# A change to a kernel

A Trainium2 kernel in Tile for eight cores. Each change is traced through the code before it is run; then its result is given, and at the end why.

## The reference

~~~python
import numpy as np
import jax
import jax.numpy as jnp
def _softmax(x, axis=-1):
    return jax.nn.softmax(x, axis=axis)
def _gelu(x):
    return jax.nn.gelu(x, approximate=True)
def _silu(x):
    return jax.nn.silu(x)
def _sigmoid(x):
    return jax.nn.sigmoid(x)
def _layernorm(x, axis=-1, eps=1e-05):
    m = jnp.mean(x, axis=axis, keepdims=True)
    v = jnp.var(x, axis=axis, keepdims=True)
    return (x - m) / jnp.sqrt(v + eps)
def _scatter_add(tgt, idx, src, axis=0):
    return tgt.at[idx].add(src)
def _segment_sum(src, seg, n):
    return jax.ops.segment_sum(src, seg, n)
kernel_name = 'mk_flamingo_gated_d1_seqx_r4_0bcec6'
def setup_float32(seed: int=0):
    np.random.seed(seed)
    _w = jnp.asarray
    def _rec_inputs():
        import jax
        import jax.numpy as jnp
        _rk = jax.random.key(0)
        x = -0.000125 + 0.9999 * jax.random.normal(jax.random.fold_in(_rk, 1), (2, 512, 1024), jnp.float32)
        _lenS = 512 - jax.random.randint(jax.random.fold_in(_rk, 7), (2,), 0, max(1, 512 // 4) + 1, jnp.int32)
        _lenS2 = 1024 - jax.random.randint(jax.random.fold_in(_rk, 8), (2,), 0, max(1, 1024 // 4) + 1, jnp.int32)
        _ctx_4096P = jax.random.normal(jax.random.fold_in(_rk, 11), (2, 16, 1024), jnp.float32)
        _ctx_4096c = jax.random.dirichlet(jax.random.fold_in(_rk, 511), 0.3 * jnp.ones((16,), jnp.float32), (2, 1024))
        _ctx_4096t = jnp.einsum('bsk,bkd->bsd', _ctx_4096c, _ctx_4096P)
        _ctx_4096t = _ctx_4096t * jax.lax.rsqrt(jnp.mean(jnp.square(_ctx_4096t)) + 1e-12) * 0.953939
        ctx_4096 = -5.72187e-05 + 0.999849 * (_ctx_4096t + 0.3 * jax.random.normal(jax.random.fold_in(_rk, 611), (2, 1024, 1024), jnp.float32))
        _g = jax.random.normal(jax.random.fold_in(_rk, 9001), (2, 1), jnp.float32)
        _g = jnp.sign(_g) * jnp.maximum(jnp.abs(_g), 1.0) + (_g == 0) * 1.0
        g_xattn = _g[0]
        g_ffn = _g[1]
        return (x, ctx_4096, g_xattn, g_ffn)
    x, ctx_4096, g_xattn, g_ffn = _rec_inputs()
    def _L0_xattn_setup():
        import jax, jax.numpy as jnp
        import numpy as np
        QMIN = 0.0
        QMAX = 255.0
        def fake_quant(x, scale, zp):
            s = scale.reshape(())
            z = zp.reshape(())
            q = jnp.clip(jnp.round(x / s + z), QMIN, QMAX)
            return (q - z) * s
        key = jax.random.key(0)
        k1, k2 = jax.random.split(key)
        B, M, K, N = (4, 512, 1024, 1024)
        x1 = jax.random.normal(k1, (B, M, K), dtype=jnp.float32)
        x2 = jax.random.normal(k2, (B, K, N), dtype=jnp.float32)
        x1_scale = jnp.full((1,), 8.0 / 255.0, dtype=jnp.float32)
        x1_zp = jnp.full((1,), 128.0, dtype=jnp.float32)
        x2_scale = jnp.full((1,), 8.0 / 255.0, dtype=jnp.float32)
        x2_zp = jnp.full((1,), 128.0, dtype=jnp.float32)
        return {'x1': x1, 'x2': x2, 'x1_scale': x1_scale, 'x1_zp': x1_zp, 'x2_scale': x2_scale, 'x2_zp': x2_zp}
    _L0_xattn_all = _L0_xattn_setup()
    _L0_xattn_in = {k: v for k, v in _L0_xattn_all.items() if k in ('x1_scale', 'x1_zp', 'x2_scale', 'x2_zp')}
    del _L0_xattn_all
    def _L0_ffn_setup():
        import jax, jax.numpy as jnp
        import numpy as np
        B, S, D, O, E, R = (4, 512, 1024, 1024, 8, 16)
        SCALING = 32.0 / 16.0
        MAX_THRESHOLD = 0.125
        key = jax.random.key(0)
        ks = jax.random.split(key, 8)
        return {'x': jax.random.normal(ks[0], (B, S, D), jnp.float32), 'W_base': jax.random.normal(ks[1], (O, D), jnp.float32) * (1.0 / np.sqrt(D)), 'b_base': jax.random.normal(ks[2], (O,), jnp.float32) * 0.02, 'W_gate': jax.random.normal(ks[3], (E, D), jnp.float32) * (1.0 / np.sqrt(D)), 'W_thr': jax.random.normal(ks[4], (D,), jnp.float32) * (1.0 / np.sqrt(D)), 'b_thr': jax.random.normal(ks[5], (1,), jnp.float32) * 0.02, 'A_w': jax.random.normal(ks[6], (E, R, D), jnp.float32) * (1.0 / np.sqrt(D)), 'B_w': jax.random.normal(ks[7], (E, O, R), jnp.float32) * (1.0 / np.sqrt(R))}
    _L0_ffn_all = _L0_ffn_setup()
    _L0_ffn_in = {k: v for k, v in _L0_ffn_all.items() if k in ('W_base', 'b_base', 'W_gate', 'W_thr', 'b_thr', 'A_w', 'B_w')}
    del _L0_ffn_all
    return {'x': x, 'ctx_4096': ctx_4096, 'g_xattn': g_xattn, 'g_ffn': g_ffn, 'L0_xattn_x1_scale': _L0_xattn_in['x1_scale'], 'L0_xattn_x1_zp': _L0_xattn_in['x1_zp'], 'L0_xattn_x2_scale': _L0_xattn_in['x2_scale'], 'L0_xattn_x2_zp': _L0_xattn_in['x2_zp'], 'L0_ffn_W_base': _L0_ffn_in['W_base'], 'L0_ffn_b_base': _L0_ffn_in['b_base'], 'L0_ffn_W_gate': _L0_ffn_in['W_gate'], 'L0_ffn_W_thr': _L0_ffn_in['W_thr'], 'L0_ffn_b_thr': _L0_ffn_in['b_thr'], 'L0_ffn_A_w': _L0_ffn_in['A_w'], 'L0_ffn_B_w': _L0_ffn_in['B_w']}
def reference_float32(x, ctx_4096, g_xattn, g_ffn, L0_xattn_x1_scale, L0_xattn_x1_zp, L0_xattn_x2_scale, L0_xattn_x2_zp, L0_ffn_W_base, L0_ffn_b_base, L0_ffn_W_gate, L0_ffn_W_thr, L0_ffn_b_thr, L0_ffn_A_w, L0_ffn_B_w):
    import jax
    import jax.numpy as jnp
    def _L0_xattn_ref(x1, x2, x1_scale, x1_zp, x2_scale, x2_zp):
        import jax, jax.numpy as jnp
        import numpy as np
        QMIN = 0.0
        QMAX = 255.0
        def fake_quant(x, scale, zp):
            s = scale.reshape(())
            z = zp.reshape(())
            q = jnp.clip(jnp.round(x / s + z), QMIN, QMAX)
            return (q - z) * s
        q1 = fake_quant(x1, x1_scale, x1_zp)
        q2 = fake_quant(x2, x2_scale, x2_zp)
        return jnp.matmul(q1, q2)
    def _L0_ffn_ref(x, W_base, b_base, W_gate, W_thr, b_thr, A_w, B_w):
        import jax, jax.numpy as jnp
        import numpy as np
        B, S, D, O, E, R = (4, 512, 1024, 1024, 8, 16)
        SCALING = 32.0 / 16.0
        MAX_THRESHOLD = 0.125
        base = jnp.einsum('bsd,od->bso', x, W_base) + b_base
        xf = x.reshape(-1, D)
        gate = jax.nn.softmax(xf @ W_gate.T, axis=-1)
        thr = jax.nn.sigmoid(xf @ W_thr + b_thr[0]) * MAX_THRESHOLD
        adapted = gate - thr[:, None]
        selected = (adapted >= 0).astype(x.dtype)
        w = adapted * selected
        wsum = jnp.sum(w, axis=-1, keepdims=True)
        wsum = jnp.where(wsum == 0, jnp.ones_like(wsum), wsum)
        w = w / wsum
        h = jnp.einsum('nd,erd->ner', xf, A_w)
        moe = jnp.einsum('ner,ne,eor->no', h, w, B_w) * SCALING
        return base + moe.reshape(base.shape)
    x = x + jnp.tanh(g_xattn[0]) * _L0_xattn_ref(_layernorm(x, axis=-1), ctx_4096, L0_xattn_x1_scale, L0_xattn_x1_zp, L0_xattn_x2_scale, L0_xattn_x2_zp)
    x = x + jnp.tanh(g_ffn[0]) * _L0_ffn_ref(_layernorm(x, axis=-1), L0_ffn_W_base, L0_ffn_b_base, L0_ffn_W_gate, L0_ffn_W_thr, L0_ffn_b_thr, L0_ffn_A_w, L0_ffn_B_w)
    return x
_drawn_inputs = setup_float32
def setup_float32(seed=0):
    import zlib
    import numpy as np
    out = dict(_drawn_inputs(seed))
    spreads = {}
    factors = {'L0_ffn_b_base': 62.626, 'L0_ffn_W_thr': 24.161}
    for name, (base, spread) in spreads.items():
        noise = np.random.default_rng([zlib.crc32(name.encode()), seed]).standard_normal(out[name].shape)
        drawn = base * np.exp(spread * noise) if base else spread * noise
        out[name] = jnp.asarray(drawn.astype(out[name].dtype))
    for name, factor in factors.items():
        out[name] = (out[name] * factor).astype(out[name].dtype)
    return out
def setup_inputs():
    return {k: jnp.asarray(v).astype(jnp.bfloat16) for k, v in setup_float32(0).items()}
def reference(**inputs):
    out = reference_float32(**{k: v.astype(jnp.float32) for k, v in inputs.items()})
    return jax.tree.map(lambda v: v.astype(jnp.bfloat16), out)
~~~

## The kernel

This version passes the check below.

~~~python
from contextlib import ExitStack
import concourse.bass as bass
import concourse.tile as tile
from concourse import mybir
from concourse.masks import make_identity
from concourse.libnrt import (PhysicalAddress, logical_to_physical_core_id, get_dma_mask_from_physical)
F32 = mybir.dt.float32
BF = mybir.dt.bfloat16
U8 = mybir.dt.uint8
ALU = mybir.AluOpType
ACT = mybir.ActivationFunctionType
AX = mybir.AxisListType
ENG = mybir.EngineType
POOL = ENG.Pool
def input_shard_spec():
    return {
        "x": ("core_a", ("core_b", "hbm"), None),
        "ctx_4096": ("core_a", None, "hbm"),
        "L0_ffn_W_base": (("hbm", "core_b"), None),
        "L0_ffn_b_base": ("hbm",),
        "L0_ffn_B_w": (None, "hbm", None),
    }
def peers(arm):
    base = arm.logical - arm.logical % 8
    return arm.logical % 8, [PhysicalAddress.from_phys(logical_to_physical_core_id(base + r, arm.node_id_4))
                             for r in range(8)]
def kernel(tc, ins, outs):
    nc = tc.nc
    V, S, G, T = nc.vector, nc.scalar, nc.gpsimd, nc.tensor
    x, ctx = ins["x"], ins["ctx_4096"]
    W, b = ins["L0_ffn_W_base"], ins["L0_ffn_b_base"]
    Wg, Wt = ins["L0_ffn_W_gate"], ins["L0_ffn_W_thr"]
    A, B = ins["L0_ffn_A_w"], ins["L0_ffn_B_w"]
    out = outs[0]
    D = 1024
    with (
        tc.tile_pool(name="sb", bufs=1) as sb,
        tc.tile_pool(name="ps", bufs=2, space=bass.MemoryType.PSUM) as ps,
        tc.tile_pool(name="pa", bufs=1, space=bass.MemoryType.PSUM) as pa,
    ):
        manual = ExitStack()
        manual.enter_context(tc.manual_schedule(engines={ENG.PE, ENG.DVE, ENG.Activation, ENG.Pool, ENG.SP}))
        def sbt(shape, name, dt=BF):
            return sb.tile(shape, dt, name=name)
        xt = sbt([128, D], "xt")
        scal = sbt([128, 7], "scal")
        ctxt = sbt([128, 8, 512], "ctxt")
        def ld_scal(q, i):
            n = ["L0_xattn_x2_scale", "L0_xattn_x2_zp", "L0_xattn_x1_scale", "L0_xattn_x1_zp",
                 "g_xattn", "g_ffn", "L0_ffn_b_thr"][i]
            q.dma_start(out=scal[:, i:i + 1], in_=ins[n][:].unsqueeze(0).to_broadcast([128, 1]))
        def ld_ctx(k):
            nc.sync.dma_start(out=ctxt[:, 2 * k:2 * k + 2, :],
                              in_=ctx[0, k * 256:(k + 1) * 256, :].rearrange("(c p) d -> p c d", p=128))
        for h in range(2):
            nc.sync.dma_start(out=xt[:, h * 512:(h + 1) * 512], in_=x[0, :, h * 512:(h + 1) * 512])
        ld_ctx(0)
        ld_scal(nc.sync, 2)
        ld_scal(nc.sync, 3)
        for k in range(1, 4):
            ld_ctx(k)
        half = sbt([128, 1], "half", F32)
        V.memset(half[:], -0.5)
        dummy = sbt([128, 1], "dummy", F32)
        S.activation(out=dummy[:], in_=half[:], func=ACT.Tanh)
        apid = nc.scalar.partition_id()
        At = sbt([128, D], "At")
        for h, off in enumerate([(apid % 2) * 512, 512 - (apid % 2) * 512]):
            nc.scalar.dma_start(out=At[:, h * 512:(h + 1) * 512],
                                in_=A[:, :, bass.ds(off, 512)].rearrange("e r d -> (e r) d"))
        pid = nc.sync.partition_id()
        offs = [(pid % 2) * 512, 512 - (pid % 2) * 512]
        Gt = sbt([9, D], "Gt")
        Wn = [sbt([128, 2, 512], f"Wn{h}") for h in range(2)]
        Bt = sbt([128, 8, 64], "Bt")
        row = sbt([2, 512], "row")
        def ld_w(h):
            nc.sync.dma_start(out=Wn[h][:], in_=W[:, bass.ds(offs[h], 512)].rearrange("(c p) d -> p c d", p=128))
        ld_w(0)
        for h in range(2):
            sl, src = slice(h * 512, (h + 1) * 512), bass.ds(offs[h], 512)
            nc.sync.dma_start(out=Gt[0:8, sl], in_=Wg[:, src])
            nc.sync.dma_start(out=Gt[8:9, sl], in_=Wt[src].unsqueeze(0))
        xo = [sbt([128, 512], f"xo{s}") for s in range(2)]
        q1T = [sbt([128, 8, 128], f"q1T{s}") for s in range(2)]
        x1 = [[sbt([128, 4, 128], f"x1_{s}{h}") for h in range(2)] for s in range(2)]
        ev = [[sbt([128, 8, 256], f"ev{s}{f}") for f in range(2)] for s in range(2)]
        WT = [[sbt([128, 4, 256], f"WT{f}{h}") for h in range(2)] for f in range(2)]
        wsb = [sbt([128, 2], f"wsb{f}") for f in range(2)]
        shared = [*WT[0], *WT[1], *wsb, xo[0], xo[1], q1T[1], x1[0][1], x1[1][1], *ev[0], *ev[1]]
        ones = sbt([128, 128], "ones")
        V.memset(ones[:], 1.0)
        zrow = sbt([128, 512], "zrow")
        V.memset(zrow[:], 0.0)
        floor = sbt([128, 9], "floor", F32)
        V.memset(floor[:], 0.0)
        V.memset(floor[:, 8:9], 1e-30)
        vv = [sbt([128, 18], f"vv{s}", F32) for s in range(2)]
        for v in vv:
            V.memset(v[:, 8:9], 0.0)
        AT = sbt([128, 8, 138], "AT")
        V.memset(AT[:, :, 137:138], 1.0 / D)
        onesD = sbt([128, 128], "onesD")
        V.memset(onesD[:], 1.0 / D)
        for i in (0, 1, 4):
            ld_scal(nc.gpsimd, i)
        ident = sbt([128, 128], "ident")
        make_identity(nc, ident[:])
        for i in (5, 6):
            ld_scal(nc.gpsimd, i)
        def bank(name):
            return pa.tile([128, 512], F32, name=name)
        def bank16(name, pool=pa):
            return pool.tile([128, 8, 128], BF, name=name)
        wb = bank("B1")
        def warm(n):
            for _ in range(n):
                T.matmul(wb[:], ones[:], zrow[:], start=True, stop=True)
        with tc.collective(replica_groups=[list(range(8))], shared_outs=[t[:] for t in shared], sems=16) as cc:
            sems = list(cc.sems)
            sx, sq, s10, s11, sw0, sw1, sws = sems[0:7]
            done, done_out = sems[7:9]
            def send(pp, me, dst, out_ap, in_ap, sem, local=None):
                cc.remote_dma(out_ap, in_ap, remote_sem=sem, pid=pp[dst].pnc, routing_id=pp[dst].rid,
                              local_sem=local or done,
                              dma_engine_mask=get_dma_mask_from_physical(pp[me].phys, pp[dst].phys))
            def swap(out_ap, in_ap, sem):
                for arm in tc.SwitchCoreId([POOL], n=512):
                    me, pp = peers(arm)
                    send(pp, me, me ^ 1, out_ap, in_ap, sem)
                cc.wait_inc(sem, 16, acquire=[out_ap])
            sc = sbt([128, 16], "sc", F32)
            u1 = sbt([128, D], "u1", U8)
            q1 = sbt([128, D], "q1")
            u2 = sbt([128, 8, 512], "u2", U8)
            q2 = sbt([128, 8, 512], "q2")
            st = sbt([128, 2, 6], "st", F32)
            mv = sbt([128, 8], "mv", F32)
            def p1(e, k, n=1):
                o, i = u2[:, k:k + n, :], ctxt[:, k:k + n, :]
                if e is S:
                    e.activation(out=o, in_=i, func=ACT.Identity, scale=sc[:, 7:8], bias=sc[:, 1:2])
                else:
                    e.tensor_scalar(out=o, in0=i, scalar1=sc[:, 7:8], scalar2=sc[:, 1:2], op0=ALU.mult, op1=ALU.add)
            def p2(e, k, n=1):
                o, i = q2[:, k:k + n, :], u2[:, k:k + n, :]
                if e is S:
                    e.activation(out=o, in_=i, func=ACT.Identity, bias=sc[:, 13:14])
                elif e is G:
                    e.tensor_scalar(out=o, in0=i, scalar1=1.0, scalar2=sc[:, 13:14], op0=ALU.mult, op1=ALU.add)
                else:
                    e.tensor_scalar(out=o, in0=i, scalar1=sc[:, 1:2], scalar2=None, op0=ALU.subtract)
            warm(15)
            for h in range(2):
                V.bn_stats(out=st[:, h, :], in_=xt[:, h * 512:(h + 1) * 512])
            V.bn_aggr(out=mv[:, 0:2], in_=st[:].rearrange("p a b -> p (a b)"))
            V.tensor_scalar_add(out=mv[:, 2:3], in0=mv[:, 1:2], scalar1=1e-5)
            G.tensor_tensor(out=mv[:, 3:4], in0=mv[:, 2:3], in1=half[:], op=ALU.pow)
            V.tensor_copy(out=sc[:, 0:2], in_=scal[:, 0:2])
            V.reciprocal(out=sc[:, 7:8], in_=sc[:, 0:1])
            V.tensor_copy(out=sc[:, 2:4], in_=scal[:, 2:4])
            V.tensor_scalar(out=sc[:, 13:14], in0=sc[:, 1:2], scalar1=-1.0, scalar2=None, op0=ALU.mult)
            V.reciprocal(out=sc[:, 4:5], in_=sc[:, 2:3])
            S.activation(out=sc[:, 9:10], in_=scal[:, 4:5], func=ACT.Tanh)
            p1(S, 0)
            p1(G, 1)
            p2(G, 1)
            V.tensor_tensor(out=mv[:, 4:5], in0=mv[:, 3:4], in1=sc[:, 4:5], op=ALU.mult)
            V.scalar_tensor_tensor(out=mv[:, 6:7], in0=mv[:, 0:1], scalar=mv[:, 4:5], in1=sc[:, 3:4],
                                   op0=ALU.mult, op1=ALU.subtract, reverse1=True)
            V.scalar_tensor_tensor(out=sc[:, 11:12], in0=sc[:, 2:3], scalar=sc[:, 0:1], in1=sc[:, 9:10],
                                   op0=ALU.mult, op1=ALU.mult)
            V.tensor_scalar(out=u1[:, 0:512], in0=xt[:, 0:512], scalar1=mv[:, 4:5], scalar2=mv[:, 6:7],
                            op0=ALU.mult, op1=ALU.add)
            S.activation(out=u1[:, 512:], in_=xt[:, 512:], func=ACT.Identity, scale=mv[:, 4:5], bias=mv[:, 6:7])
            p2(S, 0)
            for arm in tc.SwitchCoreId([POOL], n=512):
                me, pp = peers(arm)
                h = me % 2
                send(pp, me, me ^ 1, xo[1][:], xt[:, (1 - h) * 512:(2 - h) * 512], sx)
                send(pp, me, me, xo[0][:], xt[:, h * 512:(h + 1) * 512], sx)
            cc.wait_inc(sx, 32, acquire=[xo[0][:], xo[1][:]])
            p1(G, 2)
            p1(S, 4, 2)
            P = [[bank(f"{n}{i}") for i in range(2)] for n in "AB"]
            begun = {}
            def mm1(s, k, last=False):
                for m in range(4):
                    l = xo[s][:, m * 128:(m + 1) * 128] if k is None else q2[:, k, m * 128:(m + 1) * 128]
                    r = ident[:] if k is None else q1T[s][:, k, :]
                    T.matmul(P[s][m // 2][:, (m % 2) * 128:(m % 2 + 1) * 128], l, r, start=(s, m // 2) not in begun,
                             stop=last, skip_group_check=True)
                    begun[s, m // 2] = True
            def put_x1(s):
                own, sq_ = [t[:].rearrange("p a b -> p (a b)") for t in (x1[s][0], sqv[s][0])]
                V.tensor_copy(out=own[:, 0:256], in_=P[s][0][:, 0:256])
                S.activation(out=own[:, 256:], in_=P[s][1][:, 0:256], func=ACT.Copy)
                V.tensor_tensor(out=sq_[:, 0:256], in0=own[:, 0:256], in1=own[:, 0:256], op=ALU.mult)
                S.activation(out=sq_[:, 256:], in_=P[s][1][:, 0:256], func=ACT.Square)
            def tps(t, src, n):
                for j in range(8):
                    T.transpose(t[:, j, 0:n], src[:, j * 128:(j + 1) * 128], ident[0:n, 0:n])
            tq = []
            for h in range(2):
                sl = slice(h * 512, (h + 1) * 512)
                V.tensor_scalar(out=q1[:, sl], in0=u1[:, sl], scalar1=sc[:, 3:4], scalar2=sc[:, 11:12],
                                op0=ALU.subtract, op1=ALU.mult)
                t = bank16("tp", ps)
                tq.append(t)
                for j in range(4):
                    T.transpose(t[:, j, :], q1[:, (4 * h + j) * 128:(4 * h + j + 1) * 128], ident[:])
            tA = bank16("HG0")
            tps(tA, At, 128)
            for h in range(2):
                V.tensor_copy(out=q1T[0][:, 4 * h:4 * h + 4, :], in_=tq[h][:, 0:4, :])
            swap(q1T[1][:], q1T[0][:], sq)
            G.memset(Wn[1][0:1, 0, 0:1], 0.0)
            G.memset(Bt[0:1, 0, 0:1], 0.0)
            ld_w(1)
            nc.sync.dma_start(out=Bt[:], in_=B[:, :, :].rearrange("e (p c) r -> p e (c r)", c=4))
            nc.sync.dma_start(out=row[1:2, :], in_=b[:].unsqueeze(0))
            p1(S, 6)
            p2(S, 6)
            p1(G, 3)
            p2(G, 3)
            p2(V, 2)
            p1(V, 7)
            p2(V, 4)
            p2(V, 5)
            p2(V, 7)
            S.activation(out=AT[:, :, 0:128], in_=tA[:], func=ACT.Copy)
            WM = [sbt([128, 4, 256], f"WM{h}") for h in range(2)]
            wsp = [sbt([128, 2], f"wsp{h}", F32) for h in range(2)]
            wsm = sbt([128, 2], "wsm")
            junk = sbt([128, 512], "junk")
            def share(outs_, in_ap, sem):
                for arm in tc.SwitchCoreId([POOL], n=512):
                    me, pp = peers(arm)
                    o = outs_[(me // 2) % 2]
                    cc.remote_dma_fused([bass.RemoteDMATransfer(
                        dma_engine_mask=0xffff, srcs=[in_ap],
                        dsts=[bass.Dst(o, rid=pp[r].rid, pnc=pp[r].pnc, write_sem=sem.sem) for r in (me, me ^ 2)])],
                        local_sem=done)
                cc.wait_inc(sem, 32, acquire=list(outs_))
            def w_weights(h):
                w_transposes(h)
                share([WT[0][h][:], WT[1][h][:]], WM[h][:], [sw0, sw1][h])
            def w_transposes(h):
                t = ps.tile([128, 4, 2, 128], BF, name="tp")
                for kk in range(4):
                    for c in range(2):
                        T.transpose(t[:, kk, c, :], Wn[h][:, c, kk * 128:(kk + 1) * 128], ident[:])
                S.activation(out=WM[h][:].rearrange("p a b -> p (a b)"), in_=t[:].rearrange("p a b c -> p (a b c)"),
                             func=ACT.Copy)
            sqv = [[sbt([128, 4, 128], f"sqv{s}{h}") for h in range(2)] for s in range(2)]
            Bc = sbt([128, 4, 8, 16], "Bc")
            for k in (1, 0, 2, None):
                mm1(0, k)
            w_weights(0)
            for k in (4, 6, 5, 7):
                mm1(0, k)
            mm1(0, 3, last=True)
            tG = bank16("HG1")
            tps(tG, Gt, 9)
            put_x1(0)
            V.tensor_copy(out=AT[:, :, 128:136], in_=tG[:, :, 0:8])
            V.tensor_scalar(out=AT[:, :, 136:137], in0=tG[:, :, 8:9], scalar1=0.5, scalar2=None, op0=ALU.mult)
            swap(x1[1][1][:], x1[0][0][:], s11)
            ts1 = sbt([128, 4, 138], "ts1")
            ts2 = sbt([128, 2, 138], "ts2")
            G.tensor_copy(out=Bc[:], in_=Bt[:].rearrange("p e (c r) -> p c e r", c=4))
            G.tensor_tensor(out=ts1[:], in0=AT[:, 0:4, :], in1=AT[:, 4:8, :], op=ALU.add)
            G.tensor_tensor(out=ts2[:], in0=ts1[:, 0:2, :], in1=ts1[:, 2:4, :], op=ALU.add)
            for k in (None, 0, 1, 2, 3, 4, 5, 6):
                mm1(1, k)
            mm1(1, 7, last=True)
            S.activation(out=sc[:, 10:11], in_=scal[:, 5:6], func=ACT.Tanh)
            for c in range(2):
                S.activation(out=junk[:], in_=Wn[0][:, c, :], func=ACT.Copy, accum_out=wsp[0][:, c:c + 1])
            V.tensor_scalar(out=sc[:, 12:13], in0=scal[:, 6:7], scalar1=0.5, scalar2=None, op0=ALU.mult)
            V.reduce_sum(out=wsp[1][:], in_=Wn[1][:], axis=AX.X)
            V.tensor_add(out=wsm[:], in0=wsp[0][:], in1=wsp[1][:])
            V.tensor_tensor(out=sqv[1][1][:], in0=x1[1][1][:], in1=x1[1][1][:], op=ALU.mult)
            put_x1(1)
            swap(x1[0][1][:], x1[1][0][:], s10)
            share([wsb[0][:], wsb[1][:]], wsm[:], sws)
            HG = [None, None]
            def hg(s, h, first):
                if first:
                    HG[s] = bank(f"HG{s}")
                for k in range(4 * h, 4 * h + 4):
                    T.matmul(HG[s][:, 0:138], x1[s][h][:, k % 4, :], AT[:, k, :], start=(first and k % 4 == 0),
                             stop=(not first and k % 4 == 3), skip_group_check=True)
            def sumsq(s):
                for k in range(8):
                    T.matmul(HG[s][:, 138:139], sqv[s][k // 4][:, k % 4, :], onesD[:, 0:1], start=False,
                             stop=(k == 7), skip_group_check=True)
            Y = {}
            def yw(s, f, lo=0, hi=8):
                if lo == 0:
                    Y[s, f] = bank({(1, 0): "A0", (1, 1): "B0", (0, 0): "B1", (0, 1): "A1"}[s, f])
                for k in range(lo, hi):
                    T.matmul(Y[s, f][:, 0:256], x1[s][k // 4][:, k % 4, :], WT[f][k // 4][:, k % 4, :],
                             start=(k == 0), stop=False, skip_group_check=True)
            R = [sbt([128, 512], f"R{s}") for s in range(2)]
            def resid(s):
                t = bank16(["HG1", "A1"][s])
                for m in range(4):
                    T.transpose(t[:, m, :], x1[s][0][:, m, :], ident[:])
                return t[:, 0:4, :].rearrange("p m d -> p (m d)")
            gv = [sbt([128, 16], f"gv{s}", F32) for s in range(2)]
            diag = [sbt([128, 128], f"diag{s}") for s in range(2)]
            hc = [sbt([128, 138], f"hc{s}", F32) for s in range(2)]
            hw = [sbt([128, 128], f"hw{s}") for s in range(2)]
            hwT = [sbt([128, 128], f"hwT{s}") for s in range(2)]
            ms = [sbt([128, 2], f"ms{s}") for s in range(2)]
            msT = [sbt([2, 128], f"msT{s}") for s in range(2)]
            def stats(s):
                g, H = gv[s], HG[s]
                yield V.tensor_scalar(out=g[:, 0:1], in0=H[:, 137:138], scalar1=-1.0, scalar2=None, op0=ALU.mult)
                yield V.scalar_tensor_tensor(out=g[:, 2:3], in0=g[:, 0:1], scalar=g[:, 0:1], in1=H[:, 138:139],
                                             op0=ALU.mult, op1=ALU.subtract, reverse1=True)
                yield V.tensor_scalar(out=g[:, 2:3], in0=g[:, 2:3], scalar1=0.0, scalar2=1e-5, op0=ALU.max, op1=ALU.add)
                G.tensor_tensor(out=g[:, 3:4], in0=g[:, 2:3], in1=half[:], op=ALU.pow)
                yield V.scalar_tensor_tensor(out=hc[s][:], in0=sA[:], scalar=g[:, 0:1], in1=H[:, 0:138],
                                             op0=ALU.mult, op1=ALU.add)
                yield V.reduce_max(out=g[:, 4:5], in_=hc[s][:, 128:136], axis=AX.X)
                yield V.tensor_scalar(out=hc[s][:, 128:136], in0=hc[s][:, 128:136], scalar1=g[:, 4:5], scalar2=None,
                                      op0=ALU.subtract)
                yield V.tensor_copy(out=ms[s][:, 0:1], in_=g[:, 0:1])
            def gate(s):
                g, v = gv[s], vv[s]
                S.activation(out=g[:, 7:8], in_=hc[s][:, 136:137], func=ACT.Tanh, scale=g[:, 3:4], bias=sc[:, 12:13])
                S.activation(out=v[:, 0:8], in_=hc[s][:, 128:136], func=ACT.Exp, scale=g[:, 3:4],
                             accum_out=g[:, 6:7])
                yield V.tensor_tensor(out=ms[s][:, 1:2], in0=g[:, 2:3], in1=g[:, 3:4], op=ALU.mult)
                yield V.tensor_scalar(out=g[:, 7:8], in0=g[:, 7:8], scalar1=0.0625, scalar2=0.0625,
                                      op0=ALU.mult, op1=ALU.add)
                yield V.tensor_tensor(out=g[:, 7:8], in0=g[:, 7:8], in1=g[:, 6:7], op=ALU.mult)
                yield V.scalar_tensor_tensor(out=v[:, 9:18], in0=v[:, 0:9], scalar=g[:, 7:8], in1=floor[:],
                                             op0=ALU.subtract, op1=ALU.max, accum_out=g[:, 8:9])
                yield V.reciprocal(out=g[:, 9:10], in_=g[:, 8:9])
                yield V.tensor_tensor(out=hw[s][:].rearrange("p (e r) -> p e r", e=8),
                                      in0=hc[s][:, 0:128].rearrange("p (e r) -> p e r", e=8),
                                      in1=v[:, 9:17].unsqueeze(2).to_broadcast([128, 8, 16]), op=ALU.mult)
                yield V.tensor_scalar(out=diag[s][:], in0=ident[:], scalar1=g[:, 9:10], scalar2=None, op0=ALU.mult)
                yield V.tensor_tensor(out=g[:, 12:13], in0=sc[:, 10:11], in1=g[:, 3:4], op=ALU.mult)
            def take(gen, n):
                for _ in range(n):
                    next(gen, None)
            def run(*gens):
                gens = list(gens)
                while gens:
                    for one in list(gens):
                        if next(one, None) is None:
                            gens.remove(one)
            def ms_rows(s):
                t = bank16("tp", ps)
                T.transpose(t[0:2, 0, :], ms[s][:], ident[:])
                S.activation(out=msT[s][:], in_=t[0:2, 0, :], func=ACT.Copy)
            def hw_rows(s):
                t = ps.tile([128, 512], F32, name="tp")
                T.matmul(t[:, 0:128], hw[s][:], diag[s][:], start=True, stop=True)
                V.tensor_copy(out=hwT[s][:], in_=t[:, 0:128])
            BT = sbt([128, 128, 4], "BT")
            BTf = BT[:].rearrange("p o c -> p (o c)")
            def means(s, f):
                sl = slice(f * 256, (f + 1) * 256)
                T.matmul(Y[s, f][:, 0:256], msT[s][:], row[:, sl], start=False, stop=False, skip_group_check=True)
            def low_rank(s, f):
                sl = slice(f * 256, (f + 1) * 256)
                T.matmul(Y[s, f][:, 0:256], hwT[s][:], BTf[:, sl], start=False, stop=True, skip_group_check=True)
            def finish(s, f):
                sl = slice(f * 256, (f + 1) * 256)
                e = ev[s][f]
                V.scalar_tensor_tensor(out=e[:, s, :], in0=Y[s, f][:, 0:256], scalar=gv[s][:, 12:13], in1=R[s][:, sl],
                                       op0=ALU.mult, op1=ALU.add)
                first = (s, f) == (1, 0)
                arrive = sems[9:13] if first else [sems[[15, 14, None, 13][2 * s + f]]] * 4
                for arm in tc.SwitchCoreId([POOL], n=512):
                    me, pp = peers(arm)
                    if me == 0:
                        if first:
                            for sem, n, lo in zip(arrive, (16, 32, 16, 16), (0, 2, 4, 6)):
                                cc.wait_inc(sem, n, acquire=[e[:, lo:lo + 2, :] if lo else e[:, 1 ^ s, :]])
                        else:
                            cc.wait_inc(arrive[0], 80, acquire=[e[:, 0:8, :]])
                    else:
                        send(pp, me, 0, e[:, me ^ s, :], e[:, s, :], arrive[me // 2], done_out)
                        if (s, f) == (0, 1):
                            n = get_dma_mask_from_physical(pp[me].phys, pp[0].phys).bit_count()
                            cc.wait_inc(done_out, 4 * n, acquire_for_writing=[ev[i][j][:, i, :] for i in (0, 1) for j in (0, 1)],
                                        block_collective=True)
            sA = sbt([128, 138], "sA", F32)
            w_transposes(1)
            hg(1, 0, True)
            hg(1, 1, False)
            sumsq(1)
            t = bank("A1")
            for k in range(2):
                T.matmul(t[:, 0:138], ones[:], ts2[:, k, :], start=(k == 0), stop=(k == 1))
            S.activation(out=sqv[0][1][:, 0:2, :], in_=x1[0][1][:, 0:2, :], func=ACT.Square)
            st1, st0, gt1, gt0 = stats(1), stats(0), gate(1), gate(0)
            share([WT[0][1][:], WT[1][1][:]], WM[1][:], sw1)
            take(st1, 3)
            V.tensor_copy(out=sA[:], in_=t[:, 0:138])
            run(st1)
            G.tensor_tensor(out=sqv[0][1][:, 2:4, :], in0=x1[0][1][:, 2:4, :], in1=x1[0][1][:, 2:4, :], op=ALU.mult)
            tB = bank16("tp", ps)
            for c in range(4):
                T.transpose(tB[:, c, :], Bc[:, c, :, :].rearrange("p e r -> p (e r)"), ident[:])
            hg(0, 0, True)
            hg(0, 1, False)
            yw(1, 0, 0, 4)
            sumsq(0)
            tr = bank16("B1")
            for i in range(4):
                T.transpose(tr[0:1, i, :], wsb[i // 2][:, i % 2:i % 2 + 1], ident[:])
            r1 = resid(1)
            yw(1, 0, 4, 8)
            take(gt1, 2)
            S.activation(out=row[0:1, :].rearrange("p (c n) -> p c n", c=4), in_=tr[0:1, 0:4, :], func=ACT.Copy)
            S.activation(out=BT[:].rearrange("p o c -> p c o"), in_=tB[:, 0:4, :], func=ACT.Copy, scale=2.0)
            ms_rows(1)
            for one, n in ((st0, 1), (gt1, 1), (st0, 1), (gt1, 1), (st0, 2), (gt1, 3), (st0, 2), (gt1, 1)):
                take(one, n)
            S.activation(out=R[1][:], in_=r1, func=ACT.Copy)
            means(1, 0)
            yw(1, 1, 0, 4)
            hw_rows(1)
            take(gt1, 1)
            run(st0)
            yw(1, 1, 4, 8)
            low_rank(1, 0)
            cc.wait_inc(done, 128, acquire_for_writing=[xt[:], q1T[0][:], x1[0][0][:], x1[1][0][:], WM[0][:], WM[1][:],
                                                        wsm[:]], block_collective=True)
            finish(1, 0)
            means(1, 1)
            low_rank(1, 1)
            finish(1, 1)
            r0 = resid(0)
            next(gt0)
            S.activation(out=R[0][:], in_=r0, func=ACT.Copy)
            yw(0, 0)
            ms_rows(0)
            run(gt0)
            yw(0, 1, 0, 4)
            means(0, 0)
            hw_rows(0)
            yw(0, 1, 4, 8)
            low_rank(0, 0)
            finish(0, 0)
            means(0, 1)
            low_rank(0, 1)
            finish(0, 1)
        manual.close()
        oap = out[:, :, :]
        with tc.If(pid == 0):
            before = []
            for s, f in ((1, 0), (1, 1), (0, 0), (0, 1)):
                step = 131072 - 512 if s else 131072 + 512
                base = oap.offset + s * 512 + f * 256
                if (s, f) == (1, 0):
                    parts = [(base + lo * 131072, step, 2, ev[s][f][:, lo:lo + 2, :]) for lo in (0, 2, 4, 6)]
                else:
                    parts = [(base + i * step, 262144, 4, ev[s][f][:].rearrange("p (j i) c -> p i j c", i=2)[:, i, :, :])
                             for i in (0, 1)]
                for off, stride, n, src in parts:
                    dst = bass.AP(oap.tensor, off, [[1024, 128], [stride, n], [1, 256]])
                    st_ = nc.sync.dma_start(out=dst, in_=src)
                    for other in before:
                        tc.declare_no_dep(st_.ins, other.ins, reason="the regions interleave but are disjoint")
                    before.append(st_)
~~~

## The check

Each version is built for the chip and then run in the instruction-level simulator with its race detector on. The run must end, and the outputs must be finite and agree with the reference within bounds. A version can fail by a data race, a semaphore race, a deadlock, NaN or inf, wrong values, a read of memory that it has not written, or a refusal by the build. The simulator fills memory that was never written with NaN and refuses most reads of bytes that still belong to an earlier tile. Tile gives a tile its slot at its first write; tiles of one tag take their slots in the order in which the code first writes them, while other ready work may be reordered; a deadlock over slots is found when the kernel is built.

## Change 1, to the kernel above

~~~diff
--- before.py
+++ after.py
@@ -1,3 +1,4 @@
+import struct
 from contextlib import ExitStack
 import concourse.bass as bass
 import concourse.tile as tile
@@ -100,8 +101,12 @@
             V.memset(v[:, 8:9], 0.0)
         AT = sbt([128, 8, 138], "AT")
         V.memset(AT[:, :, 137:138], 1.0 / D)
-        onesD = sbt([128, 128], "onesD")
-        V.memset(onesD[:], 1.0 / D)
+        negD = sbt([128, 1], "negD")
+        V.memset(negD[:], -1.0 / D)
+        hi = struct.unpack("f", struct.pack("I", struct.unpack("I", struct.pack("f", 1e-5))[0] & 0xffff0000))[0]
+        eps = sbt([2, 1], "eps")
+        V.memset(eps[:], hi - 1e-5)
+        V.memset(eps[0:1, :], -hi)
         for i in (0, 1, 4):
             ld_scal(nc.gpsimd, i)
         ident = sbt([128, 128], "ident")
@@ -293,8 +298,9 @@
                              stop=(not first and k % 4 == 3), skip_group_check=True)
             def sumsq(s):
                 for k in range(8):
-                    T.matmul(HG[s][:, 138:139], sqv[s][k // 4][:, k % 4, :], onesD[:, 0:1], start=False,
-                             stop=(k == 7), skip_group_check=True)
+                    T.matmul(HG[s][:, 138:139], sqv[s][k // 4][:, k % 4, :], negD[:], start=False,
+                             stop=False, skip_group_check=True)
+                T.matmul(HG[s][:, 138:139], ones[0:2, :], eps[:], start=False, stop=True, skip_group_check=True)
             Y = {}
             def yw(s, f, lo=0, hi=8):
                 if lo == 0:
@@ -317,10 +323,10 @@
             msT = [sbt([2, 128], f"msT{s}") for s in range(2)]
             def stats(s):
                 g, H = gv[s], HG[s]
+                yield V.tensor_scalar(out=g[:, 1:2], in0=H[:, 137:138], scalar1=H[:, 137:138], scalar2=H[:, 138:139],
+                                      op0=ALU.mult, op1=ALU.add)
                 yield V.tensor_scalar(out=g[:, 0:1], in0=H[:, 137:138], scalar1=-1.0, scalar2=None, op0=ALU.mult)
-                yield V.scalar_tensor_tensor(out=g[:, 2:3], in0=g[:, 0:1], scalar=g[:, 0:1], in1=H[:, 138:139],
-                                             op0=ALU.mult, op1=ALU.subtract, reverse1=True)
-                yield V.tensor_scalar(out=g[:, 2:3], in0=g[:, 2:3], scalar1=0.0, scalar2=1e-5, op0=ALU.max, op1=ALU.add)
+                yield V.tensor_scalar(out=g[:, 2:3], in0=g[:, 1:2], scalar1=-1.0, scalar2=1e-5, op0=ALU.mult, op1=ALU.max)
                 G.tensor_tensor(out=g[:, 3:4], in0=g[:, 2:3], in1=half[:], op=ALU.pow)
                 yield V.scalar_tensor_tensor(out=hc[s][:], in0=sA[:], scalar=g[:, 0:1], in1=H[:, 0:138],
                                              op0=ALU.mult, op1=ALU.add)
@@ -399,57 +405,54 @@
             t = bank("A1")
             for k in range(2):
                 T.matmul(t[:, 0:138], ones[:], ts2[:, k, :], start=(k == 0), stop=(k == 1))
-            S.activation(out=sqv[0][1][:, 0:2, :], in_=x1[0][1][:, 0:2, :], func=ACT.Square)
+            S.activation(out=sqv[0][1][:], in_=x1[0][1][:], func=ACT.Square)
             st1, st0, gt1, gt0 = stats(1), stats(0), gate(1), gate(0)
             share([WT[0][1][:], WT[1][1][:]], WM[1][:], sw1)
             take(st1, 3)
             V.tensor_copy(out=sA[:], in_=t[:, 0:138])
             run(st1)
-            G.tensor_tensor(out=sqv[0][1][:, 2:4, :], in0=x1[0][1][:, 2:4, :], in1=x1[0][1][:, 2:4, :], op=ALU.mult)
             tB = bank16("tp", ps)
             for c in range(4):
                 T.transpose(tB[:, c, :], Bc[:, c, :, :].rearrange("p e r -> p (e r)"), ident[:])
+            S.activation(out=BT[:].rearrange("p o c -> p c o"), in_=tB[:, 0:4, :], func=ACT.Copy, scale=2.0)
             hg(0, 0, True)
             hg(0, 1, False)
-            yw(1, 0, 0, 4)
-            sumsq(0)
             tr = bank16("B1")
             for i in range(4):
                 T.transpose(tr[0:1, i, :], wsb[i // 2][:, i % 2:i % 2 + 1], ident[:])
+            sumsq(0)
+            yw(1, 0, 0, 4)
             r1 = resid(1)
             yw(1, 0, 4, 8)
             take(gt1, 2)
+            take(st0, 2)
             S.activation(out=row[0:1, :].rearrange("p (c n) -> p c n", c=4), in_=tr[0:1, 0:4, :], func=ACT.Copy)
-            S.activation(out=BT[:].rearrange("p o c -> p c o"), in_=tB[:, 0:4, :], func=ACT.Copy, scale=2.0)
             ms_rows(1)
-            for one, n in ((st0, 1), (gt1, 1), (st0, 1), (gt1, 1), (st0, 2), (gt1, 3), (st0, 2), (gt1, 1)):
+            for one, n in ((gt1, 1), (st0, 1), (gt1, 3), (st0, 1), (gt1, 1), (st0, 1), (gt1, 1), (st0, 1)):
                 take(one, n)
             S.activation(out=R[1][:], in_=r1, func=ACT.Copy)
+            hw_rows(1)
             means(1, 0)
             yw(1, 1, 0, 4)
-            hw_rows(1)
-            take(gt1, 1)
-            run(st0)
-            yw(1, 1, 4, 8)
             low_rank(1, 0)
             cc.wait_inc(done, 128, acquire_for_writing=[xt[:], q1T[0][:], x1[0][0][:], x1[1][0][:], WM[0][:], WM[1][:],
                                                         wsm[:]], block_collective=True)
             finish(1, 0)
+            yw(1, 1, 4, 8)
             means(1, 1)
             low_rank(1, 1)
             finish(1, 1)
             r0 = resid(0)
-            next(gt0)
+            run(st0, gt0)
             S.activation(out=R[0][:], in_=r0, func=ACT.Copy)
+            ms_rows(0)
             yw(0, 0)
-            ms_rows(0)
-            run(gt0)
-            yw(0, 1, 0, 4)
             means(0, 0)
             hw_rows(0)
-            yw(0, 1, 4, 8)
+            yw(0, 1, 0, 4)
             low_rank(0, 0)
             finish(0, 0)
+            yw(0, 1, 4, 8)
             means(0, 1)
             low_rank(0, 1)
             finish(0, 1)
~~~

### Trace

1. The hunks in order.
 - `import struct` is added.
 - `onesD` [128,128] goes. `negD` [128,1] and `eps` [2,1], both bf16, come, along with a host-side constant `hi`.
 - `sumsq`: the right operand becomes `negD[:]`, and a ninth matmul with K=2 goes into `HG[s]` column 138.
 - `stats`: the first three V instructions are rewritten, using `gv` column 1.
 - Tail: the square of `sqv[0][1]` is all on S and the G half goes. `BT` is evacuated earlier. `tr` (bank B1) moves before `sumsq(0)`, and `yw(1,0,0,4)` after it. The takes of `st0` and `gt1` are recut. `hw_rows(1)` comes before `means(1,0)`, `yw(1,1,4,8)` after `finish(1,0)`, `run(st0, gt0)` replaces two runs, and `ms_rows(0)`, `hw_rows(0)` and `yw(0,1,...)` shift. No semaphore or count changes.

2. Constants. The fp32 form of 1e-5 is 0x3727C5AC, so `hi` is 0x37270000, about 9.954e-6, exact in bf16. `V.memset(eps[:], hi - 1e-5)` puts about -4.7e-8 on both partitions, and `V.memset(eps[0:1, :], -hi)` then replaces partition 0. The second overlaps the first on one engine, and Tile tracks that write-after-write. The rows sum to -1e-5. -1/1024 is a power of two and exact. Both tiles are written before the warm matmuls, well before `sumsq(1)`. Is any use of `onesD` left? Its only printed reader was `sumsq`, now changed. SBUF use shrinks.

3. The new matmul: `T.matmul(HG[s][:, 138:139], ones[0:2, :], eps[:], ...)`. lhsT is [2,128], rhs is [2,1], the output is [128,1]; both operands are bf16 in SBUF and start at partition 0. Does the accumulation come out right?
 - `hg` opens the bank with `start=(first and k % 4 == 0)`, on columns 0:138. The Trainium skill's PSUM page says such a first matmul clears the written bits of the whole bank over its quadrants, so column 138 is clear.
 - In `sumsq`, k=0 overwrites and sets the bit; k=1..7 add; the eps matmul adds. No second start hits that bank in between.
 - Could the K=2 matmul collide with a K=128 one in the bank? The PSUM page's hazard is two writes from different row tiles. The K=128 matmul occupies every row group, those of the K=2 one included, so these are not two disjoint row tiles. It closes.

4. `stats` algebra. H137 is the mean m and H138 is now -E[x²]-1e-5. `g[:, 1:2]` = m·m + H138 = -(var+1e-5). `g[:, 2:3]` = max(-g1, 1e-5), which equals max(var,0)+1e-5 of before. `g[:, 0:1]` = -m as before, and is written before `hc` uses it. `gate` multiplies g2 by g3 = g2^-0.5, still the standard deviation. The argument of the power is at least 1e-5, so no NaN arises. Column 1 of `gv` has no other reader or writer among 0, 2, 3, 4, 6, 7, 8, 9 and 12.

5. Is `V.tensor_scalar(out=g[:, 1:2], in0=H[:, 137:138], scalar1=H[:, 137:138], scalar2=H[:, 138:139], ...)` legal? It has one PSUM tensor input and two PSUM pointer scalars. The PSUM page limits VectorE to one PSUM tensor input and says that pointer scalars do not count. Two pointer scalars must share a dtype; both are fp32. The output is fp32 SBUF. It closes.

6. Yield counts. `stats` has seven yields before and after: g1, g0, g2, hc, max, subtract, copy; the G pow runs on entering the fourth.
 - st1: `take(st1,3)` gives g1, g0, g2; then V writes `sA`; `run(st1)` issues the pow and hc, which reads `sA`. The order holds.
 - gt1: eight yields. `take` 2, then 1+3+1+1 = 6, so all eight, `diag` and g12 included. `hw_rows(1)` then finds `hw`, `diag` issued, and `finish(1,0)` finds g12.
 - st0: 2 + 1 + 1 + 1 + 1 = 6. The remaining copy into `ms[0][:, 0:1]` is the first next of `run(st0, gt0)`. gt0's first next follows and reads hc[0], finished at the sixth yield, and g3. `ms_rows(0)` comes after, so both columns of `ms[0]` are written.

7. PSUM slots, tag by tag, each with the reader that must finish first.
 - A1: `P[0][1]`, then `t` (read by the `sA` copy), then `r1` (read by S into `R[1]`), then `Y[0,1]`. The `R[1]` copy waits only on PE's transposes, and stands before `Y[0,1]` in every queue.
 - B1: `P[1][1]` (read by S in `put_x1(1)`), then `tr` (read by the S `row` copy), then `Y[0,0]`. Fine.
 - HG1: `tG`, `HG[1]` (V, finished by `run(st1)`), then `r0`. HG0: `tA`, `HG[0]`. A0: `P[0][0]`, `Y[1,0]`. B0: `P[1][0]`, `Y[1,1]`.
 - tp, two slots: w_transposes(1), tB, ms_rows(1), hw_rows(1), ms_rows(0), hw_rows(0). hw_rows(1) needs tB's reader, `BT`, now early on S. ms_rows(0) needs the `msT[1]` copy; hw_rows(0) needs the `hwT[1]` copy. All precede.

8. Could the queues close a cycle?
 - PE at `tr` waits for `wsb`, acquired on Pool by `share(..., sws)`, which comes before the sw1 share and waits for no PE work after `tr`.
 - PE at `sumsq(0)` waits for S's square, which needs `x1[0][1]` from the s10 swap, earlier on Pool.
 - S at `BT` waits for tB, whose input `Bc` is an early G copy; PE reaches tB without needing later S work.
 - V's `take(st0,2)` waits for `sumsq(0)`, and PE reaches that without needing anything later on V. PE at `ms_rows(1)` waits for `ms[1]`, written by V in `take(gt1,2)`, ahead of the st0 items.
 - V's g7 waits for S's Tanh, which S issues before `row`. PE at `hw_rows(1)` waits for V's diag; V's preceding st0 items need only HG0 and `sA`.
 - PE at `hw_rows(0)` waits for `run(st0, gt0)`, which follows `finish(1,1)` on V, whose matmuls are all earlier on PE. S's gate(0) needs the G pow, issued before the `done` wait and before core 0's long waits on Pool. No cycle is found.

9. Is a wait lost with the removed G multiply? It wrote `sqv[0][1][:, 2:4, :]`; the S square now covers all of [:, 0:4, :], tracked by the same tiles. Nothing waits on that G instruction by hand. No local instruction writes `x1[0][1]`, and the acquire stands before the S read.

10. The `done` wait with `acquire_for_writing` now precedes `yw(1,1,4,8)`. That call reads `x1[1][1]` and `WT[1][1]`, neither in the list. Sources of the sends are written nowhere after. Counts stay: done 128, arrivals 16, 32, 16, 16 and 80. The sends in `finish` keep their order (1,0), (1,1), (0,0), (0,1).

11. Accumulation of `Y`. `Y[1,0]`: k=0..3, k=4..7, means, low_rank. `Y[1,1]`: k=0..3, then `low_rank(1,0)` in another bank, then k=4..7, means, low_rank. `Y[0,1]`: k=0..3, k=4..7 after `finish(0,0)`, then means and low_rank. Each bank has one start, and every term enters before its `finish`. `means(1,0)` finds `row[0:1]` and `msT[1]` written; `row[1:2]` comes by DMA, tracked. `low_rank(1,0)` finds `hwT[1]` and `BT`.

12. Weighing. No fault was found. The riskiest new access is the V instruction with two PSUM pointer scalars, closed by the PSUM page's exemption and equal fp32 dtypes; next is the column-138 accumulation, closed by the single start in `hg`. What remains is an unseen builder rule. The forecast is a pass.

Verdict before the run: it passes the check (chance of passing: 88 in 100).

### Result

The version passed the check.

## Why change 1 passed

A near version produced NaN or inf:

~~~text
concourse.bass_interp.WorkerFailure: Worker process crashed during simulation: 1 (exit code 1), 2 (exit code 1), 3 (exit code 1), 4 (exit code 1), 5 (exit code 1), 6 (exit code 1), 7 (exit code 1), 8 (exit code 1)
Worker 1 raised bass_rust.NonfiniteError: tp_5884 has 128 nan elements, 50%
(The other workers' errors are in this exception's `raised`, and on stderr.)
~~~

From that version to this one:

~~~diff
--- before.py
+++ after.py
@@ -444,5 +444,5 @@
             finish(1, 1)
             r0 = resid(0)
-            run(gt0)
+            run(st0, gt0)
             S.activation(out=R[0][:], in_=r0, func=ACT.Copy)
             ms_rows(0)
~~~

The change splits `stats(0)` across more places, and `stats` has seven yields; the last is `V.tensor_copy(out=ms[s][:, 0:1], in_=g[:, 0:1])`. Before `r0`, the printed takes consume 2 + 1 + 1 + 1 + 1 = 6 of them, so that copy is still pending. `run(st0, gt0)` steps `st0` first and issues it. `gate(0)`'s first yield writes `ms[0][:, 1:2]`, and `ms_rows(0)` then transposes both columns, each written.

The near version had `run(gt0)` there, so nothing issued the seventh `stats(0)` instruction. Column 0 of `ms[0]` stayed unwritten, and the simulator fills unwritten memory with NaN. `T.transpose(t[0:2, 0, :], ms[s][:], ident[:])` writes 2 × 128 = 256 values into a `tp` tile; column 0 supplies 128 of them. The message says exactly that: `tp_5884 has 128 nan elements, 50%`.

The deciding rule comes from the code: a Python generator issues only the instructions that it is advanced through. The NaN fill is the check's stated rule. `gate(0)` itself was safe in both versions, because `hc[0]` is complete at the sixth yield. The parent kernel was protected by its own full `run(st0)`, placed before `low_rank(1, 0)`.

On a chip. No chip run of this version is shown, and a pass in the simulator leaves that open.

The trace in hindsight. The forecast was right. Step 6 decided it: it counts "2 + 1 + 1 + 1 + 1 = 6" and names the copy left for `run(st0, gt0)`; recounted, that holds, and it is the very write that the near version lacked. Step 12 ranked the two PSUM pointer scalars as riskiest, although the near failure shows that the generator count was the fragile place. The pass settles, for the simulator and build, the doubts on the scalar operands, the K=2 matmul in column 138 and the queue order of step 8. Two steps contain a slip that leaves the verdict untouched. In step 2 the remainder `hi - 1e-5` is about -4.6e-8, not -4.7e-8. Step 8 speaks of `wsb` "acquired on Pool" and of "core 0's long waits on Pool", but a `cc.wait_inc` without `block_collective=True` only declares the count and holds no engine: the later readers of the acquired buffers wait, here PE at `tr` and the output DMAs, while the `done` wait is a real Pool wait.

To carry over. When instructions are issued by advancing generators in pieces, total the advances against the yields and check that the last piece runs before the first reader of what the final yield writes.
